# A change to a kernel

A Trainium2 kernel in raw Bass. Each change is traced through the code before it is run; then its result is given, and at the end why.

## The inputs

From the reference program:

~~~python
kernel_name = 'mk_lm_tower_d2_tok_ids4096_r4_b8214f'
~~~

The reference program's inputs, by name, type and shape:

~~~text
x: int32 [2, 1024]
L0_tok_dim_embedding: float32 [50257, 8]
L0_tok_compatibility: float32 [8, 8]
L0_attn_Wq: float32 [1024, 1024]
L0_attn_Wk: float32 [1024, 256]
L0_attn_Wv: float32 [1024, 256]
L0_attn_Wo: float32 [1024, 1024]
L0_ffn_W_base: float32 [1024, 1024]
L0_ffn_b_base: float32 [1024]
L0_ffn_W_router: float32 [8, 1024]
L0_ffn_A: float32 [8, 16, 1024]
L0_ffn_B: float32 [8, 1024, 16]
L1_attn_Wq: float32 [1024, 1024]
L1_attn_Wk: float32 [256, 1024]
L1_attn_Wv: float32 [256, 1024]
L1_attn_Wo: float32 [1024, 1024]
L1_ffn_A: float32 [8, 16, 1024]
L1_ffn_B: float32 [8, 1024, 16]
L1_ffn_Wr: float32 [8, 1024]
L1_ffn_br: float32 [8]
~~~

## The kernel

This version passes the check below. Parts that the changes do not touch are left out, as marked.

~~~python
from contextlib import ExitStack
from itertools import count
import concourse.bass as bass
from concourse import mybir
ALU = mybir.AluOpType
ACT = mybir.ActivationFunctionType
AX_X = mybir.AxisListType.X
F32 = mybir.dt.float32
BF16 = mybir.dt.bfloat16
I32 = mybir.dt.int32
U32 = mybir.dt.uint32
ds = bass.ds
P = 128
B = 2
T = 1024
D = 1024
NT = B * T // P
TT = T // P
KD = D // P
H = 32
HKV = 8
G = H // HKV
DH = D // H
HALF = DH // 2
# ... lines 25 to 33 stand in the diff
R = 16
ER = NE * R
# ... lines 36 to 39 left out
AIM = KEEP - 3.5
MASKED = -1e18
TAKEN = -3e38
SEG = TT * (TT + 1) // 2 * P
NS = 2 * (TT - 1)
# ... lines 45 to 53 left out
def chunks(n, size=BANK):
    return [(a, min(size, n - a)) for a in range(0, n, size)]
def over_tiles(eng, step, peeled=1):
# ... lines 57 to 65 left out
    for _ in range(steps):
# ... lines 67 to 87 left out
        self.ident, self.bias, self.rope, self.arrived, self.LOADED = ident, bias, rope, arrived, loaded
# ... lines 89 to 92 left out
def token_map(nc, ids, embedding, compat, const, h_dram, w, w_in, w_dram, same, next_h, next_h_in):
    with ExitStack() as ctx:
        sb = lambda n, s, d=F32: ctx.enter_context(nc.sbuf_tensor(n, s, d))
        ps = lambda n, s: ctx.enter_context(nc.psum_tensor(n, s, F32))
        sem = lambda n: ctx.enter_context(nc.semaphore(n))
        idx = sb("tok_idx", [P, NT], I32)
        rows = sb("tok_rows", [P, NT, C])
# ... lines 100 to 103 left out
        ident, same_in = same.ident, same.arrived
# ... lines 105 to 109 left out
        ps_t = ps_h.rearrange("p a c -> p (a c)")[:, 4 * BANK:8 * BANK]
        GROUPS = P // DH
        ids_in, const_in, rows_in = sem("t_ids_in"), sem("t_const_in"), sem("t_rows_in")
        shifted, exped, prob_ready = sem("t_shifted"), sem("t_exped"), sem("t_prob_ready")
# ... lines 114 to 116 left out
        with nc.Block() as block:
            @block.gpsimd
            def _(pool):
                pool.dma_start(idx[:, :], ids).then_inc(ids_in, 16)
                pool.wait_ge(ids_in, 16)
                for j in range(NT):
                    nc.gpsimd.indirect_dma_start(
                        out=rows[:, j, :], out_offset=None, in_=embedding,
                        in_offset=bass.IndirectOffsetOnAxis(ap=idx[:, j:j + 1].bitcast(U32), axis=0),
                    ).then_inc(rows_in, 16)
            @block.sync
            def _(sp):
                same.load(sp, const)
                sp.wait_ge(cleared, 1)
                for r in range(GROUPS):
                    sp.dma_start(cmat[:, r * DH:r * DH + C], compat).then_inc(const_in, 16)
                for k in range(KD):
                    sp.dma_start(w[:, k, :], w_dram[k * P:(k + 1) * P, :]).then_inc(w_in[k], 16)
                for j in range(NT):
                    sp.wait_ge(h_ready, j + 1)
                    sp.dma_start(h_dram[j * P:(j + 1) * P, :], hout[:, j % 4, :]).then_inc(stored[j % 4], 16)
                    if j in (NT - 4, NT - 3):
                        k = j - (NT - 4)
                        sp.wait_ge(stored[k], 16)
                        sp.dma_start(next_h[:, k, :], h_dram[k * P:(k + 1) * P, :]).then_inc(next_h_in[k], 16)
                for k in range(4):
                    sp.wait_ge(stored[k], 16 * (NT // 4))
            @block.vector
            def _(dve):
# ... lines 146 to 170 left out
            def _(pe):
                pe.wait_ge(same_in, same.LOADED)
                pe.wait_ge(const_in, 16 * GROUPS)
                pe.wait_ge(prob_ready, 1)
# ... lines 175 to 183 left out
                for j in range(0, NT, 2):
                    if j >= 4:
                        pe.wait_ge(h_ready, j - 2)
                    for r in range(GROUPS):
                        t, a = j + r // 2, r % 2 * BANK
                        s0 = (t // TT) * T + a
                        m = nc.tensor.matmul(ps_h[:, t % 4, a:a + BANK], pcT[r * DH:r * DH + C, t * P:(t + 1) * P],
                                             pT[r * DH:r * DH + C, s0:s0 + BANK], start=True, stop=True,
                                             tile_position=(r * DH, 0))
# ... lines 193 to 195 left out
            def _(act):
                act.wait_ge(shifted, 1)
                nc.scalar.activation(rows[:, :, :], prob[:, :, :], ACT.Exp).then_inc(exped, 1)
                for j in range(NT):
                    act.wait_ge(map_done, j + 1)
                    if j >= 4:
                        act.wait_ge(stored[j % 4], 16 * (j // 4))
                    nc.scalar.activation(hout[:, j % 4, :], ps_h[:, j % 4, :], ACT.Tanh,
                                         scale=0.5).then_inc(h_ready, 1)
NUMBERS = count()
def wait_alone(eng, sem, value, met, met_value):
    if isinstance(value, int):
        eng.wait_ge(sem, value)
        return
    with eng.register(f"target_{next(NUMBERS)}") as target:
        eng.reg_mov(target, value)
        eng.wait_ge(met, met_value)
        eng.wait_ge(sem, target)
def project(nc, tag, w_in, use, same, h_dram, qk_dram, v_dram, w, h, h_in, rot, hn, ahead):
    with ExitStack() as ctx:
        sb = lambda n, s, d=F32: ctx.enter_context(nc.sbuf_tensor(tag + n, s, d))
        ps = lambda n, s: ctx.enter_context(nc.psum_tensor(tag + n, s, F32))
        sem = lambda n: ctx.enter_context(nc.semaphore(tag + n))
        ident, rope, const_in = same.ident, same.rope, same.arrived
# ... lines 220 to 237 stand in the diff
        v_rows = v_dram.rearrange("p (g c) -> p g c", g=HKV)
        with nc.Block() as block:
            @block.sync
            def _(sp):
                def load(j, par):
                    wait_alone(sp, hn_ready, j + 1, const_in, same.LOADED)
                    h_at = j * P + 2 * P
                    sp.dma_start(h[:, par, :], h_dram[ds(h_at, P), :]).then_inc(h_in[par], 16)
                def store_v(j, par):
                    wait_alone(sp, v_ready, j + 1, const_in, same.LOADED)
                    v_at = j * DH
                    sp.dma_start(v_rows[:, :, ds(v_at, DH)],
                                 v[:, par, :].rearrange("p (g c) -> p g c", g=HKV)).then_inc(v_out[par], 16)
                def store_qk(j, par):
# ... lines 252 to 258 stand in the diff
                    if not (isinstance(j, int) and j == 0):
                        store_qk(j - 1, 1 - par)
                step(0, 0)
# ... lines 262 to 265 left out
                for x in (*qk_out, *v_out):
                    sp.wait_ge(x, 16 * (TT // 2))
# ... lines 268 to 275 left out
            def _(pe):
# ... lines 277 to 283 left out
                def qkv(j, par, n):
                    if n == 0:
                        pe.wait_ge(hT_ready, j + 1)
                    if not (isinstance(j, int) and j == 0):
                        pe.wait_ge(rope_done, j * 3 + (n - 2))
                        if n == 2:
                            pe.wait_ge(v_ready, j)
                    for k in range(KD):
                        if isinstance(j, int) and j == 0 and n == 0:
                            pe.wait_ge(w_in[k], 16 * use)
                        m = nc.tensor.matmul(ps_qkv[:, n * BANK:(n + 1) * BANK], hT[:, par, k * P:(k + 1) * P],
# ... lines 295 to 309 stand in the diff
                    qkv(j, par, 1)
                    if not last:
                        row_transposes(j + 1, 1 - par)
                    qkv(j, par, 2)
# ... lines 314 to 320 stand in the diff
            @block.scalar
            def _(act):
                def row_evac(j, par):
                    act.wait_ge(hT_done, j + 1)
                    if not (isinstance(j, int) and j < 2):
                        act.wait_ge(qkv_done, j * 3 - 3)
                    for a, n in chunks(D):
                        m = nc.scalar.copy(hT[:, par, a:a + n], ps_h[:, a:a + n])
                    m.then_inc(hT_ready, 1)
# ... lines 330 to 336 stand in the diff
                    if not first:
                        if not (isinstance(j, int) and j < 3):
                            stored(j - 1, 1 - par, qk_out)
                        qk_evac(j - 1, 1 - par)
                def stored(j, par, sems):
                    act.wait_ge(sems[par], (j - par) * 8)
                row_evac(0, 0)
                step(0, 0, True, False)
                step(1, 1, False, False)
                step(2, 0, False, False)
                with act.Fori(0, (NT - 4) // 2) as r:
                    for c in (3, 4):
                        step(r * 2 + c, c % 2, False, False)
# ... lines 350 to 377 stand in the diff
                    if isinstance(j, int):
                        dve.wait_ge(h_in[par], 16 * (j // 2 + 1))
# ... lines 380 to 385 left out
                def rotate(j, par, n):
                    heads = (BANK if n < 2 else QK - 2 * BANK) // DH
# ... lines 388 to 394 stand in the diff
                    pos = (j % TT) * (2 * DH)
                    which = n // 2
# ... lines 397 to 402 left out
                    nc.vector.tensor_tensor(rot[:, par, a:e], rot[:, par, a:e], half[:, n, 0:e - a],
                                            ALU.add).then_inc(rope_done, 1)
                def step(j, par, first, last):
                    if not last:
                        norm(j + 1, 1 - par)
                    for n in range(3):
                        rotate(j, par, n)
                    if not (isinstance(j, int) and j < 2):
# ... lines 411 to 417 stand in the diff
                step(2, 0, False, False)
                with dve.Fori(0, (NT - 4) // 2) as r:
# ... lines 420 to 422 left out
def load_queries_keys(sp, gi, q, k, qk_dram, arrived, wait=None):
    g, b = gi % HKV, gi // HKV
# ... lines 425 to 436 stand in the diff
    if wait is not None:
        wait()
    sp.dma_start(v, v_dram[:, ds(v_at, TT * DH)]).then_inc(arrived, 16)
def store_strips(sp, gi, y, o, o_dram, done, wait):
    g, b = gi % HKV, gi // HKV
    wait()
    for m in range(2):
        c_at, t_at = g * P + (2 * y + m) * DH, b * T
        sp.dma_start(o_dram[ds(c_at, DH), ds(t_at, T)].rearrange("d (h c) -> h d c", h=2),
                     o[2 * m * DH:(2 * m + 2) * DH, :]).then_inc(done, 16)
def store_turned(sp, gi, o, o_dram, done, wait):
    g, b = gi % HKV, gi // HKV
    c_at, t_at = g * P, b * T
    wait()
    sp.dma_start(o_dram[ds(c_at, P), ds(t_at, T)], o).then_inc(done, 16)
def wait_met(eng, sem, value):
    if not (isinstance(value, int) and value <= 0):
        eng.wait_ge(sem, value)
def attention(nc, same, q, k, v, group_in, qk_dram, v_dram, o_dram, ahead):
    GROUPS = B * HKV
    LOOPS = GROUPS // 2
    PAIRED = ((7, 0), (6, 1), (5, 2), (4, 3))
    UPG = len(PAIRED)
    UNITS = 2 * UPG
    SPU = 2 * G
    STEPS = UNITS * SPU
    WIDE = TT + 1
# ... lines 464 to 470 stand in the diff
            for i in PAIRED[u % UPG]:
                for m in range(G):
# ... lines 473 to 477 left out
    with ExitStack() as ctx:
        sb = lambda n, s, d=F32: ctx.enter_context(nc.sbuf_tensor("a0_" + n, s, d))
        ps = lambda n, s: ctx.enter_context(nc.psum_tensor("a0_" + n, s, F32))
        sem = lambda n: ctx.enter_context(nc.semaphore("a0_" + n))
        ident, bias_f, const_in = same.ident, same.bias, same.arrived
        ident_b, bias_b = sb("ident_b", [P, P], BF16), sb("bias_b", [P, P], BF16)
        x_neg = sb("x_neg", [P, 4, T])
        prob = sb("prob", [P, 2, T])
        probT = sb("probT", [P, 2, G, WIDE * P])
        shift = sb("shift", [P, 4])
        total, inv = sb("total", [P, 2, SPU]), sb("inv", [P, 2, SPU])
# ... lines 489 to 495 stand in the diff
        inv_ready, wide_ready, pv_done = sem("inv_ready"), sem("wide_ready"), sem("pv_done")
        invT_ready, o_ready = sem("invT_ready"), sem("o_ready")
# ... lines 498 to 505 left out
        with nc.Block() as block:
            @block.sync
            def _(sp):
                ahead(sp)
                def store(gi, x, it):
                    store_turned(sp, gi, o[:, x, :], o_dram, o_out[x],
                                 lambda: wait_alone(sp, o_ready, it * UNITS + (x + 1) * UPG, const_in, same.LOADED))
# ... lines 513 to 519 stand in the diff
                    store(GROUPS - 2 + x, x, LOOPS - 1)
                for x in range(2):
                    sp.wait_ge(o_out[x], 16 * LOOPS)
            @block.tensor
            def _(pe):
                pe.wait_ge(const_ready, 1)
                def body(at, first, last):
                    def scores(s):
                        u, i, m, mine = PLAN[s % STEPS]
# ... lines 529 to 542 stand in the diff
                        else:
                            wait_met(pe, probT_dve, at(CHUNKS // 2, n // 2 + 1))
                    def turn(s):
                        u, i, m, mine = PLAN[s]
                        pe.wait_ge(exp_done, at(STEPS, s + 1))
# ... lines 548 to 553 left out
                    def values(u):
# ... lines 555 to 568 left out
                        for j in range(2):
                            mm = nc.tensor.transpose(ps_o[:, u % 2, (2 + j) * P:(3 + j) * P],
                                                     inv_wide[:, u % 2, j * P:(j + 1) * P], ident[:, :])
# ... lines 572 to 583 stand in the diff
                        values(UNITS - 1)
                over_pairs(pe, body)
            @block.gpsimd
            def _(pool):
                def body(at, first, last):
                    for u in range(UNITS):
                        wait_alone(pool, inv_ready, at(UNITS, u + 1), const_in, same.LOADED)
                        nc.gpsimd.tensor_copy(inv_wide[:, u % 2, :].rearrange("p (s c) -> p s c", c=DH),
                                              inv[:, u % 2, :].unsqueeze(2).to_broadcast([P, SPU, DH])).then_inc(wide_ready, 1)
                over_pairs(pool, body)
            @block.scalar
            def _(act):
                def body(at, first, last):
                    def exps(s):
                        u, i, m, mine = PLAN[s % STEPS]
                        act.wait_ge(shift_ready, at(STEPS, s + 1))
# ... lines 600 to 608 left out
                    def evac(s):
                        u, i, m, mine = PLAN[s]
                        for n, a, w in mine:
                            if n % 2 == 0:
# ... lines 613 to 615 left out
                                nc.scalar.copy(probT[:, u % 2, m, c:c + w * P],
                                               ps_t[:, n % 2, 0:w * P]).then_inc(probT_act, 1)
                    def inverse_evac(u):
                        act.wait_ge(pv_done, at(UNITS, u + 1))
                        nc.scalar.copy(invT[:, u % 2, :], ps_o[:, u % 2, 2 * P:4 * P]).then_inc(invT_ready, 1)
# ... lines 621 to 632 left out
            def _(dve):
                dve.wait_ge(const_in, same.LOADED)
                nc.vector.tensor_copy(ident_b[:, :], ident[:, :])
                nc.vector.tensor_copy(bias_b[:, :], bias_f[:, :]).then_inc(const_ready, 1)
                def body(at, first, last):
                    def fetch(s):
                        u, i, m, mine = PLAN[s % STEPS]
# ... lines 640 to 646 stand in the diff
                        for n, a, w in mine:
                            if n % 2 == 1:
# ... lines 649 to 651 left out
                                nc.vector.tensor_copy(probT[:, u % 2, m, c:c + w * P],
                                                      ps_t[:, n % 2, 0:w * P]).then_inc(probT_dve, 1)
                    def invert(u):
                        dve.wait_ge(exp_done, at(STEPS, (u + 1) * SPU))
# ... lines 656 to 679 left out
def kept_attention(nc, same, tables, const_in, q, k, v, qk_in, v_in, prob, qk_dram, v_dram, o_dram, meanwhile):
    PAIRS = B * H // 2
    PPG = G // 2
    TILES = [(m, i) for m in range(2) for i in range(TT)]
    RANKED = [(m, i) for m, i in TILES if i]
# ... lines 685 to 690 stand in the diff
        sb = lambda n, s, d=F32: ctx.enter_context(nc.sbuf_tensor("a1_" + n, s, d))
        ps = lambda n, s: ctx.enter_context(nc.psum_tensor("a1_" + n, s, F32))
        sem = lambda n: ctx.enter_context(nc.semaphore("a1_" + n))
        ident, bias_f = same.ident, same.bias
        ident_b, bias_b = sb("ident_b", [P, P], BF16), sb("bias_b", [P, P], BF16)
# ... lines 696 to 699 left out
        sign, last = sb("sign", [P, SEG + P], FP8), sb("last", [P, 2 * SEG], FP8)
# ... lines 701 to 714 left out
        limit, follow = sb("limit", [P, NS]), sb("follow", [P, NS])
        fail, marked = sb("fail", [P, NS]), sb("marked", [P, NS])
# ... lines 717 to 723 stand in the diff
        exp_done, prob_ready = sem("exp_done"), sem("prob_ready")
# ... lines 725 to 727 left out
        def ps_seg(m, i):
            return m * SEG + off(i)
# ... lines 730 to 741 left out
        def share(seq, part, parts):
            return seq[len(seq) * part // parts:len(seq) * (part + 1) // parts]
        with nc.Block() as block:
# ... lines 745 to 751 stand in the diff
                        load_next(g + 1)
                    for y in range(PPG):
                        store_strips(sp, g, y, o[:, :], o_dram, o_out,
                                     lambda: wait_alone(sp, o_ready, g * PPG + (y + 1), const_in, 48))
                        if not more and y == 0:
                            meanwhile(sp)
                    wait_alone(sp, o_out, g * 64 + 64, const_in, 48)
                    if more:
                        load_values(sp, g + 1, v[:, :], v_dram, v_in)
                load_next(0)
                with sp.Fori(0, B * HKV - 2) as g:
                    group(g, True, True)
                group(B * HKV - 2, False, True)
                group(B * HKV - 1, False, False)
            @block.tensor
# ... lines 767 to 786 stand in the diff
                        for c in range(0, w, P):
                            at = ps_seg(m, i) + a + c
# ... lines 789 to 797 left out
                    def values(n):
                        pe.wait_ge(probT_ready, (s - 2) * TURNED + (n + 3))
                        _, _, i, a, w = CH[n]
# ... lines 801 to 807 left out
                    if st["value"]:
                        if par == 0:
                            pe.wait_ge(v_in, (s - 2) * 8 + 16)
                        pe.wait_ge(prob_ready, (s - 2) * NS + NS)
# ... lines 812 to 814 left out
                        for n in range(0, NC, 2):
                            turn(*CH[n])
                            turn(*CH[n + 1])
                            if n:
# ... lines 819 to 826 stand in the diff
                def slot(s, par, st):
                    def evac(n, m, i, a, w):
                        act.wait_ge(turn_done, (s - 2) * TURNED + (n + 2))
                        nc.scalar.copy(probT[:, n % 4, 0:w], ps_t[:, (n + 1) % 3, 0:w]).then_inc(probT_ready, 1)
                    def inverse_evac():
                        act.wait_ge(turn_done, (s - 2) * TURNED + 1)
                        nc.scalar.copy(invT[:, :], ps_t[:, 0, :]).then_inc(probT_ready, 1)
# ... lines 834 to 845 left out
                    def count(p):
                        if p == 0:
                            act.drain()
                        wait_alone(act, t_ready, s * PASSES + (p + 1), const_in, 48)
# ... lines 850 to 887 left out
            def _(dve):
# ... lines 889 to 903 left out
                def slot(s, par, st):
# ... lines 905 to 1051 left out
                    def keep(r):
                        m, i = RANKED[r]
                        n = TILES.index((m, i))
                        at, w = ps_seg(m, i), (i + 1) * P
                        return nc.vector.scalar_tensor_tensor(out=prob[:, y, at:at + w], in0=x[:, y, at:at + w],
# ... lines 1057 to 1067 stand in the diff
                        dve.wait_ge(probT_ready, (s - 2) * TURNED + 1)
                        if not (isinstance(s, int) and s == 2):
                            dve.wait_ge(o_out, (s - 2) * 32)
                        nc.vector.tensor_tensor(o[:, :], ps_o[:, :], invT[:, :], ALU.mult).then_inc(o_ready, 1)
# ... lines 1072 to 1078 left out
                    def exact_where_needed():
                        dve.reg_load(which, failing[:, :])
                        with dve.If_ne(which, 0):
# ... lines 1082 to 1085 left out
                            for n in range(NS):
                                dve.reg_alu(this, which, 1 << n, ALU.bitwise_and)
                                with dve.If_ne(this, 0):
                                    select_exactly(n)
                                    if n in KEEPS[2]:
                                        keep(n)
                                dve.nop()
# ... lines 1093 to 1101 stand in the diff
                        if st["keep"]:
                            if p == 0:
                                wait_alone(dve, signs_done, s * PASSES, const_in, 48)
# ... lines 1105 to 1107 left out
                            if p == 2:
                                any_failing()
                                dve.wait_ge(exp_done, (s - 1) * (2 * TT) + 2 * TT)
                        keeps, fetches = KEEPS[p] if st["keep"] else (), FETCHES[p] if st["score"] else ()
                        gathers = GATHERS[p] if st["score"] else ()
                        if p == 2:
                            for r in keeps:
                                keep(r).then_inc(prob_ready, 1)
# ... lines 1116 to 1118 left out
                            for n in fetches:
                                fetch(n)
# ... lines 1121 to 1140 stand in the diff
                        part(p)
                        if st["search"] and p < PASSES - 1:
# ... lines 1143 to 1146 left out
def mixture(nc, tag, w_in, use, wo, base, bT, bias, base_in, rest_in, ar_dram, const, same, h_dram, o_dram, out_dram, turned, ahead, behind):
    top2 = True
    AR = ER + NE
    with ExitStack() as ctx:
        sb = lambda n, s, d=F32: ctx.enter_context(nc.sbuf_tensor(tag + n, s, d))
        ps = lambda n, s: ctx.enter_context(nc.psum_tensor(tag + n, s, F32))
        sem = lambda n: ctx.enter_context(nc.semaphore(tag + n))
        ident, const_in = same.ident, same.arrived
# ... lines 1155 to 1165 left out
        expd, best, at, at_f = sb("expd", [P, NE]), sb("best", [P, 8]), sb("at", [P, 8], U32), sb("at_f", [P, 2])
        part = sb("part", [P, 2])
        ps_wo, ps_y, ps_t = ps("ps_wo", [P, D]), ps("ps_y", [P, D]), ps("ps_t", [P, D])
# ... lines 1169 to 1175 left out
        with nc.Block() as block:
            @block.sync
            def _(sp):
                def load_o(at, par):
                    if turned:
                        sp.dma_start(o[:, par, :].rearrange("p (k c) -> p k c", c=P),
                                     o_rows[:, :, ds(at, P)]).then_inc(o_in[par], 16)
                    else:
                        sp.dma_start(o[:, par, :], o_dram[ds(at, P), :]).then_inc(o_in[par], 16)
# ... lines 1185 to 1194 left out
                def step(j, par):
                    next_at, at = j * P + 2 * P, j * P
                    if turned:
                        wait_alone(sp, wo_done, j * 2 + 2, const_in, same.LOADED)
                    else:
                        wait_alone(sp, oT_done, j + 1, const_in, same.LOADED)
                    load_o(next_at, par)
                    store(j, par, at)
                    sp.dma_start(h[:, par, :], h_dram[ds(next_at, P), :]).then_inc(h_in[par], 16)
# ... lines 1204 to 1214 left out
            def _(pe):
# ... lines 1216 to 1270 left out
                def step(j, par, first, last):
                    if not first:
                        low_transpose(j - 1)
                    if not last and not turned:
                        out_transposes(j + 1, 1 - par)
                    if not first:
                        up(j - 1, 1 - par)
                    if not last:
                        out_project(j + 1, 1 - par)
                    down(j, par)
                    if top2:
                        if first:
                            pe.wait_ge(base_in, 16)
                        dense(j, par)
                    if not last:
                        row_transposes(j + 1, 1 - par)
# ... lines 1287 to 1313 left out
                def step(j, par, first, last):
                    if not first:
                        low_evac(j - 1)
                    if not last and not turned:
                        out_evac(j + 1)
                    act.wait_ge(neg_ready, j + 1)
                    nc.scalar.activation(expd[:, :], logit[:, :], ACT.Exp, bias=neg[:, :],
                                         accum_out=total[:, :]).then_inc(exp_done, 1)
                    if not last:
                        row_evac(j + 1)
# ... lines 1324 to 1392 left out
                def step(j, par, first, last):
                    if not first:
                        finish(j - 1, 1 - par)
                    if not last:
                        residual(j + 1, 1 - par)
                    route(j, par)
# ... lines 1399 to 1402 left out
def last_mixture(nc, tag, w_in, use, wo, same, ar_dram, b_dram, bias_dram, const, h_dram, o_dram, out_dram, turned):
    AR = ER + NE
    RING = 4
    with ExitStack() as ctx:
        sb = lambda n, s, d=F32: ctx.enter_context(nc.sbuf_tensor(tag + n, s, d))
        ps = lambda n, s: ctx.enter_context(nc.psum_tensor(tag + n, s, F32))
        sem = lambda n: ctx.enter_context(nc.semaphore(tag + n))
        ident, const_in = same.ident, same.arrived
# ... lines 1411 to 1418 left out
        ps_wo, ps_y, ps_t = ps("ps_wo", [P, D]), ps("ps_y", [P, D]), ps("ps_t", [P, D])
# ... lines 1420 to 1428 left out
        with nc.Block() as block:
# ... lines 1430 to 1566 left out
            def _(dve):
# ... lines 1568 to 1609 left out
def constants():
# ... lines 1611 to 1622 left out
    share = np.clip(1 - AIM / keys, 0.02, 0.98)
    low, high = np.full(share.shape, -4.0), np.full(share.shape, 4.0)
    for _ in range(40):
# ... lines 1626 to 1636 left out
    return {"ident": np.eye(P, dtype=np.float32), "rope": np.ascontiguousarray(rope), "causal": causal,
            "search": np.ascontiguousarray(search), "bits": np.ascontiguousarray(bits), "iota": np.ascontiguousarray(iota)}
# ... lines 1639 to 1646 stand in the diff
        same_in, search_in = sem("same_in"), sem("search_in")
        h0_in, h1_in = [sem("h0_in0"), sem("h0_in1")], [sem("h1_in0"), sem("h1_in1")]
        group_in, qk_in, v_in = [sem("group_in0"), sem("group_in1")], sem("qk_in"), sem("v_in")
        base_in, rest_in = sem("base_in"), sem("rest_in")
        sb = lambda c, n, s, d=F32: c.enter_context(nc.sbuf_tensor(n, s, d))
# ... lines 1652 to 1659 left out
        rot = arena[:, free:free + 2 * QK].rearrange("p (y c) -> p y c", y=2)
        rows = arena[:, free + 2 * QK:free + 2 * (QK + D)].rearrange("p (y c) -> p y c", y=2)
        ident, causal = sb(ctx, "ident", [P, P]), sb(ctx, "causal", [P, P])
        def load_weights(sp, w, dram):
            for k in range(KD):
# ... lines 1665 to 1677 stand in the diff
            def second_group_and_weights(sp):
                load_group(sp, 1)
                load_weights(sp, wo0, t["wo0"])
                sp.dma_start(base, t["base"].rearrange("(k p) n -> p k n", p=P)).then_inc(base_in, 16)
# ... lines 1682 to 1688 stand in the diff
            same1 = Same(ident, causal, sb(now, "rope1", [P, 2, TT * 2 * DH]), same_in, 64)
            wqkv1 = sb(now, "wqkv1", [P, KD, QKV])
# ... lines 1691 to 1699 left out
                    sp.dma_start(h1_rows[:, j, :], h1[j * P:(j + 1) * P, :]).then_inc(h1_in[j], 16)
# ... lines 1701 to 1707 stand in the diff
                       lambda sp: load_weights(sp, wo1, t["wo1"]))
        last_mixture(nc, "m1_", w_in, 4, wo1, same, t["ar1"], t["b1"], t["router_bias"], const, h1, o1, out, True)
# ... lines 1710 to 1742 left out
~~~

## The check

Each version is built for the chip and then run in the instruction-level simulator with its race detector on. The run must end, and the outputs must be finite and agree with the reference within bounds. A version can fail by a data race, a semaphore race, a deadlock, NaN or inf, wrong values, a read of memory that it has not written, or a refusal by the build. The simulator fills memory that was never written with NaN and refuses most reads of bytes that still belong to an earlier tile. The race detector takes semaphore waits and drains, with what follows from them, as order. Queue order serves between TensorE's matmuls and transposes, except in the row-tile case below; on another engine it does not order a compute instruction's write after an earlier compute instruction's read, whatever the distance. It also counts as data races, when nothing orders them, two engines on one PSUM bank and 32-partition quadrant, reads included; two matmuls from different row tiles of one tiling mode into one bank and quadrant; and two Pool instructions in which different Q7 cores both read or both write the same 16 partitions, the cores being counted from each operand's start partition. A wait on an engine's compute instruction covers its earlier compute instructions. Most reads of SBUF or PSUM bytes last written under another tensor's name are refused, padding included.

## Change 1, to the kernel above

~~~diff
--- before.py
+++ after.py
@@ -25,9 +25,7 @@
 QK = (H + HKV) * DH
 QKV = QK + HKV * DH
 NQK = QK // P
-SPLITS = 3
-Q_PARTS = ((0, 0, 0, 1), (1, 2, 1, 2))
-K_PARTS = ((0, 1, 2, 0), (1, 0, 2, 1))
+STRIPS = P // DH
 BANK = 512
 C = 8
 NE = 8
@@ -220,18 +218,15 @@
         hT = sb("hT", [P, 2, KD * P])
         half = sb("half", [P, 3, BANK])
         v = sb("v", [P, 2, HKV * DH])
-        part = sb("part", [P, 2, SPLITS * QK], BF16)
-        qkT = sb("qkT", [P, 2, SPLITS * QK], BF16)
-        ident_b = sb("ident_b", [P, P], BF16)
+        qkT = sb("qkT", [P, 2, QK])
         stats, mv, rstd = sb("stats", [P, 2, 12]), sb("mv", [P, 2, 2]), sb("rstd", [P, 2, 4])
         ps_qkv = ps("ps_qkv", [P, 3 * BANK])
         ps_h = ps("ps_h", [P, 2 * BANK])
-        ps_qk = ctx.enter_context(nc.psum_tensor(tag + "ps_qk", [P, 3, 2 * BANK], BF16))
+        ps_qk = ps("ps_qk", [P, 3, BANK])
         hn_ready, hT_done, hT_ready = sem("hn_ready"), sem("hT_done"), sem("hT_ready")
         qkv_done, rope_done, v_ready = sem("qkv_done"), sem("rope_done"), sem("v_ready")
         qkT_done, qkT_ready = sem("qkT_done"), sem("qkT_ready")
-        parts_ready, const_ready = sem("parts_ready"), sem("const_ready")
-        TURNS = chunks(SPLITS * QK, 2 * BANK)
+        TURNS = chunks(QK)
         NQ = len(TURNS)
         qk_out, v_out = [sem("qk_out0"), sem("qk_out1")], [sem("v_out0"), sem("v_out1")]
         qk_rows = qk_dram.rearrange("(k p) c -> p k c", p=P)
@@ -252,7 +247,7 @@
                     wait_alone(sp, qkT_ready, j * NQ + NQ, const_in, same.LOADED)
                     qk_at = j * P
                     sp.dma_start(qk_rows[:, :, ds(qk_at, P)],
-                                 qkT[:, par, :].rearrange("p (k c) -> p k c", k=SPLITS * NQK)).then_inc(qk_out[par], 16)
+                                 qkT[:, par, :].rearrange("p (k c) -> p k c", k=NQK)).then_inc(qk_out[par], 16)
                 def step(j, par):
                     load(j, par)
                     store_v(j, par)
@@ -295,15 +290,12 @@
                                              w[:, k, n * BANK:(n + 1) * BANK], start=(k == 0), stop=(k == KD - 1))
                     m.then_inc(qkv_done, 1)
                 def qk_transposes(j, par):
-                    pe.wait_ge(parts_ready, j + 1)
                     if not (isinstance(j, int) and j == 0):
                         pe.wait_ge(qkT_ready, j * NQ)
                     for t, (a, n) in enumerate(TURNS):
-                        if t >= 3:
-                            pe.wait_ge(qkT_ready, j * NQ + (t - 2))
+                        pe.wait_ge(rope_done, j * 3 + (t + 1))
                         for c in range(0, n, P):
-                            m = nc.tensor.transpose(ps_qk[:, t % 3, c:c + P], part[:, par, a + c:a + c + P],
-                                                    ident_b[:, :])
+                            m = nc.tensor.transpose(ps_qk[:, t, c:c + P], rot[:, par, a + c:a + c + P], ident[:, :])
                         m.then_inc(qkT_done, 1)
                 def step(j, par, first, last):
                     qkv(j, par, 0)
@@ -314,7 +306,6 @@
                     if not first:
                         qk_transposes(j - 1, 1 - par)
                 pe.wait_ge(const_in, same.LOADED)
-                pe.wait_ge(const_ready, 1)
                 row_transposes(0, 0)
                 over_tiles(pe, step)
                 qk_transposes(NT - 1, (NT - 1) % 2)
@@ -330,7 +321,7 @@
                 def qk_evac(j, par):
                     for t, (a, n) in enumerate(TURNS):
                         act.wait_ge(qkT_done, j * NQ + (t + 1))
-                        nc.scalar.copy(qkT[:, par, a:a + n], ps_qk[:, t % 3, 0:n]).then_inc(qkT_ready, 1)
+                        nc.scalar.copy(qkT[:, par, a:a + n], ps_qk[:, t, 0:n]).then_inc(qkT_ready, 1)
                 def step(j, par, first, last):
                     if not last:
                         row_evac(j + 1, 1 - par)
@@ -350,28 +341,6 @@
                 step(NT - 1, (NT - 1) % 2, False, True)
                 stored(NT - 1, (NT - 1) % 2, qk_out)
                 qk_evac(NT - 1, (NT - 1) % 2)
-            @block.gpsimd
-            def _(pool):
-                def step(j, par, first, last):
-                    x = rot[:, par, :]
-                    hi, mid, lo = (part[:, par, k * QK:(k + 1) * QK] for k in range(SPLITS))
-                    if not (isinstance(j, int) and j < 2):
-                        pool.wait_ge(qkT_done, j * NQ - NQ)
-                    wait_alone(pool, rope_done, j * 3 + 3, const_in, same.LOADED)
-                    nc.gpsimd.tensor_copy(hi, x)
-                    pool.drain()
-                    nc.gpsimd.tensor_tensor(x, x, hi, ALU.subtract)
-                    pool.drain()
-                    nc.gpsimd.tensor_copy(mid, x)
-                    pool.drain()
-                    nc.gpsimd.tensor_tensor(lo, x, mid, ALU.subtract).then_inc(parts_ready, 1)
-                step(0, 0, True, False)
-                step(1, 1, False, False)
-                with pool.Fori(0, (NT - 4) // 2) as r:
-                    for c in (2, 3):
-                        step(r * 2 + c, c % 2, False, False)
-                step(NT - 2, 0, False, False)
-                step(NT - 1, 1, False, True)
             @block.vector
             def _(dve):
                 def norm(j, par):
@@ -388,7 +357,7 @@
                     a, e = n * BANK, n * BANK + heads * DH
                     dve.wait_ge(qkv_done, j * 3 + n + 1)
                     if n == 0 and not (isinstance(j, int) and j < 2):
-                        dve.wait_ge(parts_ready, j - 1)
+                        dve.wait_ge(qkT_done, (j - 1) * NQ)
                     x = ps_qkv[:, a:e].rearrange("p (h c) -> p h c", c=DH)
                     y = rot[:, par, a:e].rearrange("p (h c) -> p h c", c=DH)
                     z = half[:, n, 0:e - a].rearrange("p (h c) -> p h c", c=DH)
@@ -411,7 +380,6 @@
                         dve.wait_ge(v_out[par], (j - par) * 8)
                     nc.vector.tensor_copy(v[:, par, :], ps_qkv[:, QK:QKV]).then_inc(v_ready, 1)
                 dve.wait_ge(const_in, same.LOADED)
-                nc.vector.tensor_copy(ident_b[:, :], ident[:, :]).then_inc(const_ready, 1)
                 norm(0, 0)
                 step(0, 0, True, False)
                 step(1, 1, False, False)
@@ -425,12 +393,26 @@
     q_at, k_at, t_at = g * P, g * DH + H * DH, b * T
     if wait is not None:
         wait()
-    for x in range(2):
-        for r in range(4):
-            rows = slice(r * DH, (r + 1) * DH)
-            sp.dma_start(q[rows, x, :, :], qk_dram[ds(q_at + Q_PARTS[x][r] * QK, P), ds(t_at, T)].rearrange(
-                "(m d) t -> d m t", d=DH)).then_inc(arrived, 16)
-            sp.dma_start(k[rows, x, :], qk_dram[ds(k_at + K_PARTS[x][r] * QK, DH), ds(t_at, T)]).then_inc(arrived, 16)
+    heads = qk_dram[ds(q_at, P), ds(t_at, T)].rearrange("(y m d) t -> m d y t", m=2, d=DH)
+    for r in range(STRIPS):
+        rows = slice(r * DH, (r + 1) * DH)
+        sp.dma_start(q[rows, :, :], heads[r // 2]).then_inc(arrived, 16)
+        sp.dma_start(k[rows, :], qk_dram[ds(k_at, DH), ds(t_at, T)]).then_inc(arrived, 16)
+def pair_scores(nc, ps, q, k, i, ident_b, bias_b):
+    half = (i + 1) * P // 2
+    for r in range(STRIPS):
+        rows, m, a = slice(r * DH, (r + 1) * DH), r // 2, r % 2
+        nc.tensor.matmul(ps[:, m, a, 0:half], q[rows, i * P:(i + 1) * P], k[rows, a * half:(a + 1) * half], start=True,
+                         stop=False, tile_position=(r * DH, 0), skip_group_check=True)
+    done = []
+    for m in range(2):
+        for a in range(2) if i == 0 else (1,):
+            c, w = (0, half) if i == 0 else (half - P, P)
+            at = a * half if i == 0 else 0
+            last = nc.tensor.matmul(ps[:, m, a, c:c + w], ident_b[:, :], bias_b[:, at:at + w], start=False, stop=True,
+                                    skip_group_check=True)
+        done.append(last)
+    return done
 def load_values(sp, gi, v, v_dram, arrived, wait=None):
     g, b = gi % HKV, gi // HKV
     v_at = g * (NT * DH) + b * (TT * DH)
@@ -464,7 +446,7 @@
     SHARES = {i: [(0, i + 1)] if i < 4 else [(0, (i + 1) // 2), ((i + 1) // 2, i + 1 - (i + 1) // 2)] for i in range(TT)}
     CPU = sum(G * len(SHARES[i]) for i in PAIRED[0])
     CHUNKS = UNITS * CPU
-    LOADED = 16 * 17
+    LOADED = 16 * 9
     def plan():
         n, steps = 0, []
         for u in range(UNITS):
@@ -489,7 +471,7 @@
         inv_wide = sb("inv_wide", [P, 2, SPU * DH])
         invT = sb("invT", [P, 2, 2 * P])
         o = sb("o", [P, 2, T])
-        ps_s, ps_t, ps_o = ps("ps_s", [P, 2, 2 * BANK]), ps("ps_t", [P, 2, BANK]), ps("ps_o", [P, 2, BANK])
+        ps_s, ps_t, ps_o = ps("ps_s", [P, 2, 2, BANK]), ps("ps_t", [P, 2, BANK]), ps("ps_o", [P, 2, BANK])
         const_ready = sem("const_ready")
         s_done, shift_ready, exp_done, t_done = sem("s_done"), sem("shift_ready"), sem("exp_done"), sem("t_done")
         probT_act, probT_dve = sem("probT_act"), sem("probT_dve")
@@ -513,7 +495,7 @@
                 with sp.Fori(0, LOOPS - 1) as it:
                     for x in range(2):
                         store(it * 2 + x, x, it)
-                        load_queries_keys(sp, it * 2 + (2 + x), q[:, x, :, :, :], k[:, x, :, :], qk_dram, group_in[x],
+                        load_queries_keys(sp, it * 2 + (2 + x), q[:, x, :, :], k[:, x, :], qk_dram, group_in[x],
                                           lambda: wait_alone(sp, o_out[x], it * 16 + 16, const_in, same.LOADED))
                         load_values(sp, it * 2 + (2 + x), v[:, x, :], v_dram, group_in[x])
                 for x in range(2):
@@ -529,14 +511,9 @@
                         x = u // UPG
                         if s % (STEPS // 2) == 0:
                             pe.wait_ge(group_in[x], at(LOADED, (s // STEPS + 1) * LOADED))
-                        wait_met(pe, shift_ready, at(STEPS, s - 1))
-                        for a, w in chunks((i + 1) * P):
-                            for y in range(2):
-                                nc.tensor.matmul(ps_s[:, s % 2, a:a + w], q[:, x, y, m, i * P:(i + 1) * P],
-                                                 k[:, x, y, a:a + w], start=(y == 0), stop=False,
-                                                 skip_group_check=True)
-                        nc.tensor.matmul(ps_s[:, s % 2, i * P:(i + 1) * P], ident_b[:, :], bias_b[:, :], start=False,
-                                         stop=True, skip_group_check=True).then_inc(s_done, 1)
+                        wait_met(pe, shift_ready, at(STEPS, s))
+                        for done in pair_scores(nc, ps_s, q[:, x, m // 2, :], k[:, x, :], i, ident_b, bias_b):
+                            done.then_inc(s_done, 1)
                     def evacuated(n):
                         if n % 2 == 0:
                             wait_met(pe, probT_act, at(CHUNKS // 2, n // 2 + 1))
@@ -572,12 +549,10 @@
                         mm.then_inc(pv_done, 1)
                     if first:
                         scores(0)
-                        scores(1)
-                        scores(2)
                     for s in range(STEPS):
+                        if s % 2 == 0 and (s + 2 < STEPS or not last):
+                            scores(s + 2)
                         turn(s)
-                        if s + 3 < STEPS or not last:
-                            scores(s + 3)
                         if s % SPU == 1 and not (first and s < SPU):
                             values(s // SPU - 1)
                     if last:
@@ -640,7 +615,7 @@
                         dve.wait_ge(s_done, at(STEPS, s + 1))
                         wait_met(dve, exp_done, at(STEPS, s - 3))
                         c, w = s % 4, (i + 1) * P
-                        nc.vector.tensor_scalar(x_neg[:, c, 0:w], ps_s[:, s % 2, 0:w], -1.0, None, ALU.mult, ALU.min,
+                        nc.vector.tensor_scalar(x_neg[:, c, 0:w].rearrange("p (a c) -> p a c", a=2), ps_s[:, s % 2, :, 0:w // 2], -1.0, None, ALU.mult, ALU.min,
                                                 accum_out=shift[:, c:c + 1]).then_inc(shift_ready, 1)
                     def evac(s):
                         u, i, m, mine = PLAN[s]
@@ -685,6 +660,8 @@
     CH = [(n, m, i, a, w) for n, (m, i, a, w) in enumerate(
         (m, i, a, w) for i in range(TT) for a, w in chunks((i + 1) * P) for m in range(2))]
     NC = len(CH)
+    PAIRED = [(m, i) for i in range(TT) for m in range(2)]
+    RANKED_PAIRED = [RANKED.index(t) for t in PAIRED if t[1]]
     SHORT = [n for n, (m, i) in enumerate(RANKED) if i == 1]
     SHORT_W = 2 * P
     with ExitStack() as ctx:
@@ -717,7 +694,7 @@
         code, codeT = sb("code", [P, 32]), sb("codeT", [P, 32])
         codes, failing = sb("codes", [1, P], I32), sb("failing", [1, 1], I32)
         best, floor, everything = sb("best", [P, 8]), sb("floor", [P, 1]), sb("everything", [P, 1])
-        ps_s, ps_t, ps_o = ps("ps_s", [P, 2, 2 * BANK]), ps("ps_t", [P, 3, BANK]), ps("ps_o", [P, BANK])
+        ps_s, ps_t, ps_o = ps("ps_s", [P, 2, 2, BANK]), ps("ps_t", [P, 3, BANK]), ps("ps_o", [P, BANK])
         const_ready, o_out = sem("const_ready"), sem("o_out")
         s_done, x_ready = sem("s_done"), sem("x_ready")
         t_ready, signs_done = sem("t_ready"), sem("signs_done")
@@ -745,7 +722,7 @@
             @block.sync
             def _(sp):
                 def load_next(g):
-                    load_queries_keys(sp, g + 1, q[:, :, :, :], k[:, :, :], qk_dram, qk_in,
+                    load_queries_keys(sp, g + 1, q[:, :, :], k[:, :], qk_dram, qk_in,
                                       lambda: wait_alone(sp, s_done, g * (4 * TT) + 4 * TT, const_in, 48))
                 def group(g, ahead, more):
                     if ahead:
@@ -767,20 +744,13 @@
             def _(pe):
                 pe.wait_ge(const_ready, 1)
                 def slot(s, par, st):
-                    def scores(n):
-                        m, i = TILES[n]
-                        if n == 0 and (1 - par) == 0:
-                            pe.wait_ge(qk_in, (s + 1) * 128 + 256)
-                        if not (isinstance(s, int) and s < 0 and n < 2):
-                            pe.wait_ge(x_ready, (s + 1) * (2 * TT) + (n - 1))
-                        head = ((1 - par) * 2) + m
-                        for a, w in chunks((i + 1) * P):
-                            for y in range(2):
-                                nc.tensor.matmul(ps_s[:, n % 2, a:a + w], q[:, y, head, i * P:(i + 1) * P],
-                                                 k[:, y, a:a + w], start=(y == 0), stop=False,
-                                                 skip_group_check=True)
-                        nc.tensor.matmul(ps_s[:, n % 2, i * P:(i + 1) * P], ident_b[:, :], bias_b[:, :], start=False,
-                                         stop=True, skip_group_check=True).then_inc(s_done, 1)
+                    def scores(i):
+                        if i == 0 and (1 - par) == 0:
+                            pe.wait_ge(qk_in, (s + 1) * 64 + 128)
+                        if not (isinstance(s, int) and s < 0 and i == 0):
+                            pe.wait_ge(x_ready, (s + 1) * (2 * TT) + 2 * i)
+                        for done in pair_scores(nc, ps_s, q[:, 1 - par, :], k, i, ident_b, bias_b):
+                            done.then_inc(s_done, 1)
                     def turn(n, m, i, a, w):
                         if n >= 2:
                             pe.wait_ge(probT_ready, (s - 2) * TURNED + (n - 1))
@@ -819,8 +789,8 @@
                                 values(n - 2)
                         values(NC - 2)
                     if st["score"]:
-                        for n in range(2 * TT):
-                            scores(n)
+                        for i in range(TT):
+                            scores(i)
                 over_slots(pe, slot)
             @block.scalar
             def _(act):
@@ -1057,11 +1027,12 @@
                                                               scalar=limit[:, r:r + 1], in1=prob[:, y, at:at + w],
                                                               op0=ALU.is_ge, op1=ALU.mult,
                                                               accum_out=total[:, y, n:n + 1])
-                    def fetch(n):
-                        m, i = TILES[n]
-                        at, w = ps_seg(m, i), (i + 1) * P
-                        dve.wait_ge(s_done, (s + 1) * (2 * TT) + (n + 1))
-                        nc.vector.tensor_scalar(x[:, y, at:at + w], ps_s[:, n % 2, 0:w], 1.0, None, ALU.mult, ALU.max,
+                    def fetch(k):
+                        m, i = PAIRED[k]
+                        n, at, w = TILES.index((m, i)), ps_seg(m, i), (i + 1) * P
+                        dve.wait_ge(s_done, (s + 1) * (2 * TT) + (k + 1))
+                        nc.vector.tensor_scalar(x[:, y, at:at + w].rearrange("p (a c) -> p a c", a=2),
+                                                ps_s[:, m, :, 0:w // 2], 1.0, None, ALU.mult, ALU.max,
                                                 accum_out=top[:, y, n:n + 1]).then_inc(x_ready, 1)
                     def normalise():
                         dve.wait_ge(pv_done, (s - 2) * (NC // 2) + NC // 2)
@@ -1093,9 +1064,9 @@
                         dve.nop()
                         dve.drain()
                     RANKS = [range(0, TT), range(TT, NS), (), (), ()]
-                    KEEPS = [(), (), range(0, TT - 1), range(TT - 1, NS - 2), range(NS - 2, NS)]
-                    FETCHES = [(), (), range(0, 4), range(4, 12), range(12, 2 * TT)]
-                    GATHERS = [(), (), (), range(0, 3), range(3, NS - 4)]
+                    KEEPS = [(), (), RANKED_PAIRED[:8], RANKED_PAIRED[8:12], RANKED_PAIRED[12:]]
+                    FETCHES = [(), (), range(0, 6), range(6, 12), range(12, 2 * TT)]
+                    GATHERS = [(), (), (), RANKED_PAIRED[:8], RANKED_PAIRED[8:]]
                     def part(p):
                         if st["search"]:
                             count_short(p)
@@ -1121,20 +1092,26 @@
                             if st["value"]:
                                 normalise()
                         elif p > 2:
-                            for k in range(max(len(keeps), len(fetches))):
-                                if k == len(keeps):
+                            for r in keeps[:2]:
+                                keep(r).then_inc(prob_ready, 1)
+                            keeps, gathers = keeps[2:], gathers if p == 3 else gathers[:2]
+                            dve.drain()
+                            for k in range(0, len(fetches), 2):
+                                for n in fetches[k:k + 2]:
+                                    fetch(n)
+                                for r in keeps[k:k + 2]:
+                                    keep(r).then_inc(prob_ready, 1)
+                                if k >= len(keeps):
                                     dve.drain()
-                                for r in keeps[k:k + 1]:
-                                    keep(r).then_inc(prob_ready, 1)
-                                for n in fetches[k:k + 1]:
-                                    fetch(n)
-                                for n in share(gathers, k, 4) if k < 4 else ():
+                                for n in share(gathers, k // 2, len(fetches) // 2):
                                     gather(n, y)
+                                if k < len(keeps):
+                                    dve.drain()
                         if p == 4 and st["keep"]:
                             invert()
                         if p == 4 and st["score"]:
                             dve.drain()
-                            for n in range(NS - 4, NS):
+                            for n in RANKED_PAIRED[-4:]:
                                 gather(n, y)
                             start(y)
                     for p in range(PASSES):
@@ -1639,8 +1616,8 @@
 def build(nc, t, out, const):
     dram = lambda n, s, d=F32: nc.dram_tensor(n, s, d, kind="Internal").ap()
     h0, h1 = dram("h0", (B * T, D)), dram("h1", (B * T, D))
-    qk0, v0, o0 = dram("qk0", (SPLITS * QK, B * T), BF16), dram("v0", (P, HKV * NT * DH)), dram("o0", (D, B * T))
-    qk1, v1, o1 = dram("qk1", (SPLITS * QK, B * T), BF16), dram("v1", (P, HKV * NT * DH)), dram("o1", (D, B * T))
+    qk0, v0, o0 = dram("qk0", (QK, B * T)), dram("v0", (P, HKV * NT * DH)), dram("o0", (D, B * T))
+    qk1, v1, o1 = dram("qk1", (QK, B * T)), dram("v1", (P, HKV * NT * DH)), dram("o1", (D, B * T))
     with ExitStack() as ctx:
         sem = lambda n: ctx.enter_context(nc.semaphore(n))
         w_in = [sem(f"w_in{k}") for k in range(KD)]
@@ -1665,13 +1642,13 @@
                 sp.dma_start(w[:, k, :], dram[k * P:(k + 1) * P, :]).then_inc(w_in[k], 16)
         with ExitStack() as now:
             same = Same(ident, causal, sb(now, "rope0", [P, 2, TT * 2 * DH]), same_in, 48)
-            q0, k0 = sb(now, "q0", [P, 2, 2, G, T], BF16), sb(now, "k0", [P, 2, 2, T], BF16)
+            q0, k0 = sb(now, "q0", [P, 2, G // 2, T]), sb(now, "k0", [P, 2, T])
             vals0 = sb(now, "vals0", [P, 2, TT * DH])
             with nc.sbuf_tensor("h0_rows", [P, 2, D], F32) as h0_rows:
                 token_map(nc, t["ids"], t["embedding"], t["compat"], const, h0, wqkv0, w_in, t["wqkv0"], same, h0_rows,
                           h0_in)
                 def load_group(sp, x):
-                    load_queries_keys(sp, x, q0[:, x, :, :, :], k0[:, x, :, :], qk0, group_in[x])
+                    load_queries_keys(sp, x, q0[:, x, :, :], k0[:, x, :], qk0, group_in[x])
                     load_values(sp, x, vals0[:, x, :], v0, group_in[x])
                 project(nc, "p0_", w_in, 1, same, h0, qk0, v0, wqkv0, h0_rows, h0_in, rot, rows,
                         lambda sp: load_group(sp, 0))
@@ -1682,7 +1659,7 @@
                 sp.dma_start(b0, t["b0"]).then_inc(rest_in, 16)
                 sp.dma_start(base_bias, t["base_bias"].partition_broadcast(P)).then_inc(rest_in, 16)
             attention(nc, same, q0, k0, vals0, group_in, qk0, v0, o0, second_group_and_weights)
-        q1, k1 = sb(ctx, "q1", [P, 2, G, T], BF16), sb(ctx, "k1", [P, 2, T], BF16)
+        q1, k1 = sb(ctx, "q1", [P, G // 2, T]), sb(ctx, "k1", [P, T])
         vals1 = sb(ctx, "vals1", [P, TT * DH])
         tables = sb(ctx, "search", [P, 3, NS]), sb(ctx, "iota", [P, 8]), sb(ctx, "bits", [P, NS])
         with ExitStack() as now:
@@ -1701,7 +1678,7 @@
             mixture(nc, "m0_", w_in, 2, wo0, base, b0, base_bias, base_in, rest_in, t["ar0"], const, same, h0, o0, h1,
                     True, projection_weights, first_rows)
             def first_group(sp):
-                load_queries_keys(sp, 0, q1[:, :, :, :], k1[:, :, :], qk1, qk_in)
+                load_queries_keys(sp, 0, q1[:, :, :], k1[:, :], qk1, qk_in)
                 load_values(sp, 0, vals1[:, :], v1, v_in)
             project(nc, "p1_", w_in, 3, same1, h1, qk1, v1, wqkv1, h1_rows, h1_in, rot, rows, first_group)
         kept_attention(nc, same, tables, search_in, q1, k1, vals1, qk_in, v_in, prob, qk1, v1, o1,
~~~

### Trace

1. Hunks in order.
- Constants: `SPLITS` and the part tables go; `STRIPS = 4`.
- `project`: `part`, `ident_b`, `parts_ready`, `const_ready` and the Pool block go. `qkT` is fp32 `[P,2,1280]`, `ps_qk` fp32 `[P,3,512]`, `TURNS = chunks(1280)`, `NQ = 3`. Transposes read `rot` after `rope_done`; `rotate` waits on `qkT_done`.
- `load_queries_keys`: 8 DMAs in place of 16; new `pair_scores` with four row tiles.
- `attention`: `LOADED = 144`, `ps_s [P,2,2,512]`, `scores` on even `s` only, `fetch` reads two banks.
- `kept_attention`: `PAIRED`, `RANKED_PAIRED`, `qk_in` count, `scores(i)`, `fetch(k)`, new `KEEPS/FETCHES/GATHERS`, new interleaving.
- `build`: fp32 `qk0/qk1`, `q0`, `k0`, `q1`, `k1` reshaped.

2. Space. `ps_qk` was 3 × 1024 bf16 and is 3 × 512 fp32, three banks either way; 3 + 2 + 3 = 8. `ps_s` stays four banks. `q0` is 2·2·1024·4 = 16 KiB (was 32), `k0` 8 KiB (same), `qkT` 10 KiB (was 15). Nothing grows.

3. `project` on `rot`. `TURNS` = (0,512), (512,512), (1024,256). `rotate` n = 2 has (1280−1024)/32 = 8 heads, columns 1024..1280, so chunk t is rotate t. The transpose waits `rope_done >= 3j+t+1`, exactly that rotate. Is `rot[:, par]` overwritten too early? `rotate(j,0)` waits `qkT_done >= (j−1)·3`: j = 2 gives 3, all transposes of tile 0, same parity; j = 15 gives 42, tiles 0..13. Any cycle? TensorE issues `qk_transposes(j−2)` at the end of step j−1, needing `rope_done` 3j−3 and `qkT_ready` of tile j−3, neither of which depends on `rotate(j)`. Reuse of `ps_qk[:, t]` is closed by `qkT_ready >= j·NQ`. The removed Pool block took with it waits on `qkT_done` and `rope_done`, both now on the consumers. `ident` is fp32 like `rot`, loaded behind `const_in`. The store has 1280 = 10·128 = `NQK` blocks.

4. Loads. Rows of the group split `(y m d)` with y = 2, m = 2, d = 32: head = 2y+m. Strips 0,1 hold m = 0, strips 2,3 hold m = 1; `heads[m]` is `[32,2,1024]`, the shape of `q[rows,:,:]`. All 128 partitions of `q` and `k` are written. Eight DMAs give 128, the values add 16: 144 = `LOADED`. In `kept_attention`, `(s+1)·64+128` at s = −1 is 128, at s = 1 is 256, one group per two slots.

5. `pair_scores`, first four matmuls. Strip r writes `ps[:, r//2, r%2, 0:half]`, banks 0..3, one per row tile, so these four do not share a bank. `half` = 64 at i = 0 and 512 at i = 7, within a bank. `tile_position` row `r·32` equals the operands' start partition.

6. Bias placement. For i = 1, `half` = 128, a = 1 holds keys 128..255 and c = 0, w = 128: the diagonal. For i = 2, `half` = 192, c = 64 is key 256: the diagonal again. For i = 0 each half gets its 64 bias columns. `start=True` set the written bits on those columns, so the bias accumulates.

7. Do the bias matmuls collide with the row-tile matmuls? The bias matmul has K = 128, the full array, and follows four K = 32 tiles into the same banks with no wait. The check names "two matmuls from different row tiles of one tiling mode"; a full-array matmul is another tiling mode. The Trainium skill, "TensorE: Matmul & The Clock Gate", states that matmuls start and end in program order. The next call writes bank r from the same row tile r as before, behind a semaphore wait. This closes on the wording of the rule, but some risk remains here.

8. `attention` counts. `scores(s)` for even s gives two `s_done` increments, for steps s and s+1. `plan` runs m innermost over G = 4, so s and s+1 share i and have m = 2y, 2y+1, and `ps_s[:, s%2]` matches. `scores(s+2)` waits `shift_ready >= s+2`, both fetches of the previous pair, covering all four banks. `fetch(s)` waits `s_done >= s+1`. At i > 0 bank (0,0) has no bias matmul; the increment on the later matmul covers it. `fetch(s)` reads banks 0,1 while the m = 1 bias matmul writes banks 2,3: disjoint. Total increments stay 64 per body. `group_in` is waited at s = 0, 32, 64, all even.

9. Deadlock in `attention`? `scores(s+2)` now precedes `turn(s)` and needs `fetch(s+1)`. The old order put `scores(s+2)` after `turn(s−1)`, and VectorE's `fetch(s+1)` needed `scores(s+1)`, after `turn(s−2)`. The new `fetch(s+1)` needs `scores(s)`, before `turn(s−2)`. It may sit on VectorE after `evac(s−1)` at most without a cycle. The old code had `scores(s+3)` needing `fetch(s+1)` before `turn(s+1)`, which allows it after `evac(s)`; that placement would hang. The VectorE order is in lines left out. The old prologue of three `scores` before `turn(0)` needs `fetch(0)` early, and `x_neg` has four slots, both consistent with fetch running ahead.

10. `kept_attention` counts. `scores(i)` waits `x_ready >= (s+1)·16+2i`, both fetches of pair i−1; `fetch(k)` waits for increment k+1, with `PAIRED[k]` = (k%2, k//2). `top` keeps the `TILES` index. TensorE `turn` waits for all `NS` keeps before it starts, so keep order is free.

11. Is `x[:, y]` fetched over before `keep` reads it? `keep` and `fetch` share `x[:, y]`. `RANKED_PAIRED` runs i = 1..7, m inner. p = 2: keeps i = 1..4, then fetches i = 0..2; the lines between are left out, and the old code had the same dependence with keeps m0 i1..7. p = 3: keeps i = 5, drain, fetch i = 3, keeps i = 6, gathers, drain; fetch i = 4; drain; fetch i = 5, kept before a drain. p = 4: keeps i = 7, drain, fetch 6, drain, fetch 7. Each write follows a drain after the read of its tile.

12. Gathers read fetched tiles. p = 3: eight gathers in shares [0:2], [2:5], [5:8] of i = 1,1,2,2,3,3,4,4. Trip k = 0 gathers i = 1, fetched in p = 2. Trip k = 2 gathers (0,2), (1,2), (0,3), after a drain. Trip k = 4 gathers (1,3), (0,4), (1,4), all fetched by k = 2. p = 4: `gathers[:2]` is i = 5, one per trip, after drains; the last four, i = 6,7, follow the final drain. All 14 are gathered once. The gathers at k = 0 come without a fresh drain, but their tiles had the drain after `keeps[:2]`. The body of `gather` is left out. `exact_where_needed` uses `n in KEEPS[2]`, still `RANKED` indices.

13. Weighing. No fault shows in the printed lines: counts agree, banks are disjoint per row tile, reads follow drains. The riskiest new access is the full-array bias matmul into banks just written by row tiles, closed by its different tiling mode and TensorE program order; next is the reorder of step 9, resting on `wait_met(pe, shift_ready, at(STEPS, s))` and an unseen VectorE order. The forecast is a pass, with a race or hang as the possible alternatives.

Verdict before the run: it passes the check (chance of passing: 62 in 100).

### Result

The version deadlocked.

~~~text
DeadlockException: Deadlock detected!
simulate(): machine quiescent with 17 timeline(s) still parked — deadlock:
  core 0 I-11654: parked on SemWait { wait: SyncWait { sync_type: semaphore, id: 203, ant_name: Some("a1_prob_ready"), wait_mode: sem_ge_imm, wait_value: Some(448), wait_reg: None }, receive_overhead_ns: 12 }
  core 0 I-13058: parked on SemWait { wait: SyncWait { sync_type: semaphore, id: 204, ant_name: Some("a1_turn_done"), wait_mode: sem_ge_imm, wait_value: Some(776), wait_reg: None }, receive_overhead_ns: 8 }
  core 0 I-18359: parked on SemWait { wait: SyncWait { sync_type: semaphore, id: 206, ant_name: Some("a1_pv_done"), wait_mode: sem_ge_imm, wait_value: Some(384), wait_reg: None }, receive_overhead_ns: 11 }
[cut]
~~~

## Trying a fix

The message, cut after three of 17 timelines, parks `a1_prob_ready` at 448 = 31·14 + 14, TensorE's wait in the last value slot. `a1_turn_done` at 776 and `a1_pv_done` at 384 = 31·12 + 12 wait behind it. At p = 3, `keeps[:2]` runs i = 5, and the two keeps of i = 6 sit inside `for k in range(0, len(fetches), 2)`. Without `st["score"]`, `fetches` is empty, so they are dropped. Likely the last two pairs are kept in such slots: 30·14 + 2·12 = 444, below 448. The replaced loop ran to `max(len(keeps), len(fetches))`. A repair must issue the leftover keeps. Emitting them after the loop keeps the interleaving; a longer loop range would divide by zero in `share`. Keeps at p = 2 stand outside such a loop.

~~~diff
--- before.py
+++ after.py
@@ -1108,4 +1108,6 @@
                                 if k < len(keeps):
                                     dve.drain()
+                            for r in keeps[len(fetches):]:
+                                keep(r).then_inc(prob_ready, 1)
                         if p == 4 and st["keep"]:
                             invert()
~~~

With six fetches at p = 3 the added slice is empty, so scoring slots stay as they were. Without fetches it holds both keeps of i = 6, giving 14 per pair and 448 in all. The drain after `keeps[:2]` at p = 4 stands between them and `invert`. No memory or semaphore is added. What remains is a race that the deadlock hid, above all the full-array bias matmuls of `pair_scores`, or a gather order resting on left-out lines. A pass is likely. Chance of passing: 83 in 100.

The patched version passed the check.

The run confirms the cause and the forecast: with the leftover keeps issued, the program ends, with outputs in bounds and no race reported. It was not run on a chip. The patch cures the fault. It adds no wait or drain and gives up no part of the change: where `fetches` is non-empty the added slice is empty. The change's hunks were run together, so none is proven alone. The flags of each slot are set in lines left out, so the count of 444 rests on the printed offsets: `fetch` serves pair s + 1 and the keeps serve pair s − 1, so with 32 pairs the slots s = 31 and s = 32 keep pairs 30 and 31 without scoring.

## Why change 1 failed

The deciding rule is a count in the code: a wait for at least a count is met only if the program issues that many increments. TensorE's `pe.wait_ge(prob_ready, (s - 2) * NS + NS)` needs as many increments as pairs 0 to s − 2 have keeps, `NS` each, whichever stages a slot runs. A later pair's keeps can fill the count of an earlier wait in place of missing ones, but nothing can fill that of the last. Before the change, `range(max(len(keeps), len(fetches)))` issued every keep even where `fetches` was empty. A chip would hang as well (not run); the Trainium skill, "Debugging Trainium Hangs", names unsatisfiable semaphore waits as a cause of hangs.

The trace in hindsight. Step 10 closed with "TensorE `turn` waits for all `NS` keeps before it starts, so keep order is free", without counting whether every slot issues all 14. Step 11 ran p = 3 as "keeps i = 5, drain, fetch i = 3, keeps i = 6", which holds only where `st["score"]` is true. No step visited a slot with `keep` on and `score` off. The printed line `FETCHES[p] if st["score"] else ()` and the removal of `max(len(keeps), len(fetches))` in the diff were enough to find it. "No fault shows in the printed lines" and "counts agree" in step 13 were therefore false.

The counts of step 4 hold. The accesses weighed in steps 7 and 9 stand unchanged in the patched version and did not fail the check.

To carry over. When a pipelined loop with stage flags is rewritten so that one stage's instructions are issued inside a loop bounded by another stage's list, recount the semaphore increments for each combination of flags that a slot can have, above all where that list is empty or shorter, and compare the running total with each of the consumer's waits.
